# First raw-Bass version of the field-pair projection kernel: PSUM step plan, four-engine semaphore protocol and host-side weight packing

A Trainium2 kernel in raw Bass, reviewed for correctness before it was run.

## The reference

~~~python
import numpy as np
import jax
import jax.numpy as jnp
def _softmax(x, axis=-1):
    return jax.nn.softmax(x, axis=axis)
def _gelu(x):
    return jax.nn.gelu(x, approximate=True)
def _silu(x):
    return jax.nn.silu(x)
def _sigmoid(x):
    return jax.nn.sigmoid(x)
def _layernorm(x, axis=-1, eps=1e-05):
    m = jnp.mean(x, axis=axis, keepdims=True)
    v = jnp.var(x, axis=axis, keepdims=True)
    return (x - m) / jnp.sqrt(v + eps)
def _scatter_add(tgt, idx, src, axis=0):
    return tgt.at[idx].add(src)
def _segment_sum(src, seg, n):
    return jax.ops.segment_sum(src, seg, n)
kernel_name = 'mk_rec_standalone_d1_rec_r8_19b5a3'
def setup_inputs(seed: int=0):
    np.random.seed(seed)
    _w = jnp.asarray
    def _rec_inputs():
        import jax
        import jax.numpy as jnp
        _rk = jax.random.key(seed)
        r_x = 7.22013e-05 + 1.00017 * jax.random.normal(jax.random.fold_in(_rk, 1), (2048, 32, 64), jnp.float32)
        return r_x
    r_x = _rec_inputs()
    def _L0_rec_setup():
        import jax, jax.numpy as jnp
        import numpy as np
        from itertools import combinations
        NUM_FIELDS = 32
        INPUT_DIM = 64
        BATCH = 512
        PAIRS = np.array(list(combinations(range(NUM_FIELDS), 2)), dtype=np.int32)
        key = jax.random.key(seed)
        k1, k2 = jax.random.split(key)
        x = jax.random.normal(k1, (BATCH, NUM_FIELDS, INPUT_DIM), dtype=jnp.float32)
        W = jax.random.normal(k2, (PAIRS.shape[0], INPUT_DIM, INPUT_DIM), dtype=jnp.float32) * 0.05
        return {'x': x, 'W': W}
    _L0_rec_all = _L0_rec_setup()
    _L0_rec_in = {k: v for k, v in _L0_rec_all.items() if k in ('W',)}
    del _L0_rec_all
    return {'r_x': r_x, 'L0_rec_W': _L0_rec_in['W']}
def reference(r_x, L0_rec_W):
    import jax
    import jax.numpy as jnp
    def _L0_rec_ref(x, W):
        import jax, jax.numpy as jnp
        import numpy as np
        from itertools import combinations
        NUM_FIELDS = 32
        INPUT_DIM = 64
        BATCH = 512
        PAIRS = np.array(list(combinations(range(NUM_FIELDS), 2)), dtype=np.int32)
        pi = jnp.asarray(PAIRS[:, 0])
        pj = jnp.asarray(PAIRS[:, 1])
        xi = x[:, pi, :]
        xj = x[:, pj, :]
        proj = jnp.einsum('bpd,pod->bpo', xi, W)
        return proj * xj
    y = _L0_rec_ref(r_x, L0_rec_W)
    return y
_drawn_inputs = setup_inputs
def setup_inputs(seed=0):
    import zlib
    import numpy as np
    out = dict(_drawn_inputs(seed))
    spreads = {}
    factors = {}
    for name, (base, spread) in spreads.items():
        noise = np.random.default_rng([zlib.crc32(name.encode()), seed]).standard_normal(out[name].shape)
        drawn = base * np.exp(spread * noise) if base else spread * noise
        out[name] = jnp.asarray(drawn.astype(out[name].dtype))
    for name, factor in factors.items():
        out[name] = (out[name] * factor).astype(out[name].dtype)
    return out
~~~

## The kernel

A first version; none has passed the check yet.

The kernel computes, for all 496 field pairs, the projection of x_i through W[pair] and multiplies it by x_j, over 16 batch tiles of 128 rows. Even and odd fields occupy the lower and upper 64 contraction rows, so two K=64 matmuls can run side by side on the array into separate PSUM banks. All weights stay in SBUF. Activations are double buffered, PSUM is split into two buffers of two halves, and products are staged in five slots from which each group of pairs is stored in one wide DMA.

~~~python
from contextlib import ExitStack
import concourse.bass as bass
from concourse import mybir
F32 = mybir.dt.float32
ALU = mybir.AluOpType
P = 128
BANK = 512
HALF_BUF = 2 * BANK
PSUM_BUFS = 2
SLOTS = 5
def pair_index(i, j, fields):
    return i * (2 * fields - i - 1) // 2 + (j - i - 1)
def plan(fields, dim):
    fit = HALF_BUF // dim
    m_groups = [[m] for m in range(8)] + [[8, 9], [10, 11, 12, 13, 14, 15]]
    groups = []
    for ms in m_groups:
        steps = []
        held = None
        for m in ms:
            i = 2 * m
            length = fields - 1 - i
            n_steps = -(-length // fit)
            if n_steps == 1 and held is not None and held + length <= fit:
                held += length
                steps[-1][0].append((i, i + 1, length))
                if length > 1:
                    steps[-1][1].append((i + 1, i + 2, length - 1))
                continue
            done = [0, 0]
            for s in range(n_steps):
                segs = []
                for h in range(2):
                    total = length - h
                    upto = -(-total * (s + 1) // n_steps)
                    segs.append([(i + h, i + h + 1 + done[h], upto - done[h])])
                    done[h] = upto
                steps.append(segs)
            held = length if n_steps == 1 else None
        first = pair_index(2 * ms[0], 2 * ms[0] + 1, fields)
        last_m = ms[-1]
        end = pair_index(2 * last_m + 2, 2 * last_m + 3, fields) if 2 * last_m + 3 < fields \
            else fields * (fields - 1) // 2
        groups.append((ms, steps, first, end))
    return groups
def w_column(i, fields):
    return sum(fields - 1 - 2 * m for m in range(i // 2))
def field_pair_project(nc, x, xt, wt, out, fields, dim):
    batch = x.shape[0]
    tiles = batch // P
    groups = plan(fields, dim)
    n_groups = len(groups)
    steps_per_tile = sum(len(g[1]) for g in groups)
    loops = tiles // 2
    uses_per_loop = 2 * steps_per_tile // PSUM_BUFS
    slot_uses_per_loop = 2 * n_groups // SLOTS
    slot_pairs = max(end - first for _, _, first, end in groups)
    assert n_groups % SLOTS == 0 and tiles % 2 == 0
    with ExitStack() as ctx:
        def sb(name, shape):
            return ctx.enter_context(nc.sbuf_tensor(name, shape, F32))
        def sem(name):
            return ctx.enter_context(nc.semaphore(name))
        w_sb = sb("w_sb", [P, wt.shape[1]])
        x_sb = [sb(f"x_sb{h}", [P, fields * dim]) for h in range(2)]
        xt_sb = [sb(f"xt_sb{h}", [P, fields // 2, P]) for h in range(2)]
        staged = [sb(f"staged{s}", [P, slot_pairs * dim]) for s in range(SLOTS)]
        proj = [[ctx.enter_context(nc.psum_tensor(f"proj{b}_{h}", [P, HALF_BUF], F32)) for h in range(2)]
                for b in range(PSUM_BUFS)]
        w_loaded = [sem(f"w_loaded{g}") for g in range(n_groups)]
        x_loaded = [sem(f"x_loaded{h}") for h in range(2)]
        xt_loaded = [sem(f"xt_loaded{h}") for h in range(2)]
        projected = [[sem(f"projected{b}_{h}") for h in range(2)] for b in range(PSUM_BUFS)]
        scaled = [[sem(f"scaled{b}_{h}") for h in range(2)] for b in range(PSUM_BUFS)]
        stored = [sem(f"stored{s}") for s in range(SLOTS)]
        block = ctx.enter_context(nc.Block())
        @block.scalar
        def _(act):
            w_edges = [w_column(2 * g[0][0], fields) * dim for g in groups] + [wt.shape[1]]
            act.dma_start(xt_sb[0][:], xt[0]).then_inc(xt_loaded[0], 16)
            for g in range(n_groups):
                act.dma_start(w_sb[:, w_edges[g]:w_edges[g + 1]],
                              wt[:, w_edges[g]:w_edges[g + 1]]).then_inc(w_loaded[g], 16)
                if g == 0:
                    act.dma_start(x_sb[0][:], x[0:P, :]).then_inc(x_loaded[0], 16)
            act.dma_start(xt_sb[1][:], xt[1]).then_inc(xt_loaded[1], 16)
            act.dma_start(x_sb[1][:], x[P:2 * P, :]).then_inc(x_loaded[1], 16)
            with act.Fori(1, loops) as t:
                for h in range(2):
                    last = (h + 1) * steps_per_tile - 1
                    buf, use = last % PSUM_BUFS, last // PSUM_BUFS
                    for half in range(2):
                        act.wait_ge(projected[buf][half], uses_per_loop * (t - 1) + use + 1)
                    act.dma_start(xt_sb[h][:], xt[bass.ds(2 * t + h, 1), :, :, :].rearrange("a p m b -> p (a m) b")
                                  ).then_inc(xt_loaded[h], 16)
                    for half in range(2):
                        act.wait_ge(scaled[buf][half], uses_per_loop * (t - 1) + use + 1)
                    act.dma_start(x_sb[h][:], x[bass.ds((2 * t + h) * P, P), :]).then_inc(x_loaded[h], 16)
        @block.tensor
        def _(pe):
            with pe.Fori(0, loops) as t:
                count = 0
                for h in range(2):
                    pe.wait_ge(xt_loaded[h], 16 * t + 16)
                    for g, (_, steps, _, _) in enumerate(groups):
                        if h == 0:
                            pe.wait_ge(w_loaded[g], 16)
                        for k, step in enumerate(steps):
                            buf, use = count % PSUM_BUFS, count // PSUM_BUFS
                            work = [[], []]
                            for half, segs in enumerate(step):
                                at = 0
                                for i, j0, n in segs:
                                    col = (w_column(i, fields) + j0 - i - 1) * dim
                                    left = n * dim
                                    while left:
                                        w = min(left, BANK - at % BANK)
                                        work[half].append((i, at, col, w))
                                        at, col, left = at + w, col + w, left - w
                            for half in range(2):
                                pe.wait_ge(scaled[buf][half], uses_per_loop * t + use)
                            for n in range(max(len(work[0]), len(work[1]))):
                                for half in range(2):
                                    if n >= len(work[half]):
                                        continue
                                    i, at, col, w = work[half][n]
                                    rows = slice(half * dim, (half + 1) * dim)
                                    mm = nc.tensor.matmul(proj[buf][half][:, at:at + w],
                                                          xt_sb[h][rows, i // 2, :], w_sb[rows, col:col + w],
                                                          start=True, stop=True)
                                    if n == len(work[half]) - 1:
                                        mm.then_inc(projected[buf][half], 1)
                            count += 1
        @block.vector
        def _(dve):
            with dve.Fori(0, loops) as t:
                count = 0
                slot_use = 0
                for h in range(2):
                    dve.wait_ge(x_loaded[h], 16 * t + 16)
                    for g, (_, steps, first, _) in enumerate(groups):
                        slot, slot_use = (h * n_groups + g) % SLOTS, (h * n_groups + g) // SLOTS
                        dve.wait_ge(stored[slot], 16 * slot_uses_per_loop * t + 16 * slot_use)
                        for k, step in enumerate(steps):
                            buf, use = count % PSUM_BUFS, count // PSUM_BUFS
                            for half, segs in enumerate(step):
                                dve.wait_ge(projected[buf][half], uses_per_loop * t + use + 1)
                                at = 0
                                for i, j0, n in segs:
                                    to = (pair_index(i, j0, fields) - first) * dim
                                    mul = nc.vector.tensor_tensor(
                                        staged[slot][:, to:to + n * dim], proj[buf][half][:, at:at + n * dim],
                                        x_sb[h][:, j0 * dim:(j0 + n) * dim], ALU.mult)
                                    at += n * dim
                                mul.then_inc(scaled[buf][half], 1)
                            count += 1
        @block.sync
        def _(sp):
            with sp.Fori(0, loops) as t:
                count = 0
                for h in range(2):
                    for g, (_, steps, first, end) in enumerate(groups):
                        slot = (h * n_groups + g) % SLOTS
                        count += len(steps)
                        buf, use = (count - 1) % PSUM_BUFS, (count - 1) // PSUM_BUFS
                        for half in range(2):
                            sp.wait_ge(scaled[buf][half], uses_per_loop * t + use + 1)
                        sp.dma_start(out[bass.ds((2 * t + h) * P, P), first * dim:end * dim],
                                     staged[slot][:, 0:(end - first) * dim]).then_inc(stored[slot], 16)
            for s in range(SLOTS):
                sp.wait_ge(stored[s], 16 * slot_uses_per_loop * loops)
def kernel(r_x, L0_rec_W):
    import numpy as np
    import concourse.bacc as bacc
    from concourse.bass_utils import run_bass_kernel_spmd
    batch, fields, dim = r_x.shape
    pairs = L0_rec_W.shape[0]
    xt = np.ascontiguousarray(np.asarray(r_x).reshape(batch // P, P, fields // 2, 2, dim).transpose(0, 3, 4, 2, 1)
                              ).reshape(batch // P, P, fields // 2, P)
    by_pair = np.asarray(L0_rec_W).transpose(2, 0, 1)
    width = w_column(fields, fields)
    wt = np.zeros((2, dim, width, dim), by_pair.dtype)
    for i in range(fields - 1):
        n = fields - 1 - i
        p = pair_index(i, i + 1, fields)
        c = w_column(i, fields)
        wt[i % 2, :, c:c + n] = by_pair[:, p:p + n]
    arrays = {
        "x_dram": np.ascontiguousarray(r_x).reshape(batch, fields * dim),
        "xt_dram": xt,
        "wt_dram": wt.reshape(P, width * dim),
    }
    nc = bacc.Bacc("TRN2", target_bir_lowering=False, num_devices=1)
    aps = [nc.dram_tensor(n, a.shape, F32, kind="ExternalInput").ap() for n, a in arrays.items()]
    out = nc.dram_tensor("out_dram", (batch, pairs * dim), F32, kind="ExternalOutput").ap()
    field_pair_project(nc, *aps, out, fields, dim)
    r = run_bass_kernel_spmd(nc, [arrays], core_ids=[0])
    return r.results[0]["out_dram"].reshape(batch, pairs, dim)
~~~

## The check

The check is the build for the chip, then a run in the instruction-level simulator with its race detector on. The run must end, and the outputs must be finite and agree with the reference within bounds. The ways it can end:

A. it passes
B. a data race: two accesses to the same memory (SBUF, PSUM or DRAM) that nothing orders, a PSUM bank conflict among them
C. a semaphore race: a wait that different increments can meet, or an increment or clear that is not ordered with a wait and can change what the wait sees
D. deadlock or hang: instructions wait on each other for ever, whether the build finds the cycle, the simulator stops, or the run times out
E. NaN or inf turns up in an output or on the way
F. wrong values: finite, but they differ from the reference by more than the check allows
G. a read of memory that was never written or still holds another tile's data, or an access out of bounds
H. the build refuses the kernel: no space, an operand or instruction that the hardware rules do not allow, or a check of the builder such as low-precision accumulation
I. the chip stops the program with an error

## The review, before the run

**Plan.** `fit` is 16 pairs. Lengths for m=0..15 are 31, 29, ..., 1.
- Groups 0–7 take two steps each and group 8 takes two.
- Group 9 takes three steps: {10}, {11,12} with 9+7=16, and {13,14,15} with 5+3+1=9.
- `steps_per_tile` is therefore 21, and one loop trip has 42 steps, so `uses_per_loop` = 21 is exact.
- Ten groups over five slots give `slot_uses_per_loop` = 4, also exact.
- Every step has work in both halves. The last has (27,28,4) and (29,30,2) in half 1, so `mul` and the final `mm` always exist.

**Space.** The weights take 64 KiB per partition, x and xt take 16 KiB each, and staging takes 5 × 66 × 256 B = 82.5 KiB. The total is 178.5 KiB, which fits. PSUM uses four tensors of two banks, exactly all eight.

**PSUM.** PE waits `scaled[buf][half] >= 21t+use` for both halves before writing. DVE waits `projected[buf][half] >= 21t+use+1` before reading.
- The halves lie in different banks, so DVE can read half 0 while PE still writes half 1.
- Row tile 0 writes only `proj[b][0]` and row tile 64 only `proj[b][1]`, so two row tiles never meet in one bank.
- `w = min(left, BANK - at % BANK)` keeps each matmul inside a bank. In step {11,12} the pieces are 512, 64 and 448.
- Two `start=True` matmuls share that last bank. The Trainium skill's PSUM page says the flag clears written bits and not data, and nothing accumulates here, so the first piece survives.

**Activations.** Tile h ends at step 20 (buf 0, use 10) or step 41 (buf 1, use 20).
- ScalarE's `last` formula gives the same numbers, with `uses_per_loop * (t - 1)` for the previous trip.
- `xt_sb[h]` is reloaded after both `projected` waits, and `x_sb[h]` after both `scaled` waits.
- A second load on `x_loaded[h]` or `xt_loaded[h]` is issued only after a consumer waited for the first, so no two in-flight DMAs share a semaphore.

**Staging.** DVE waits `stored[slot] >= 64t + 16*slot_use` before overwriting a slot.
- SP waits for both halves of the group's last step. DVE is in order, so earlier steps and earlier segments of that group are complete by then.
- A slot's next store cannot be issued before its previous one finished.
- The final wait is 16·4·8 = 512, which matches 32 stores per slot.

**Deadlock.** All initial loads are issued without waits. ScalarE's loop has seven trips, for tiles 2 to 15. Loading a tile needs only the previous use of its buffer, and stores need only DVE. No cycle was found.

**Weights.** Ten separate `w_loaded` semaphores cover contiguous column ranges with edges at `w_column(2*ms[0])`. PE waits for each before its first use. The zero padding in the odd half is never read.

**Indices and layout.** `xt` row = parity·64 + d, column = batch row. `wt` row = parity·64 + d, column = (pair column)·64 + o. Contraction is therefore over d, as in `bpd,pod->bpo`. DVE multiplies by `x_sb[h][:, j0*dim:...]`, which is x_j. Group ranges cover all 496 pairs, for example 0..61 for group 0 and 66 pairs for group 9. Every staged column that is stored has been written.

**Operand rules and numerics.** Everything is fp32. `tensor_tensor` has one PSUM input and one SBUF input and writes SBUF. The stationary and moving operands start on the same partition, 0 or 64. Moving width is at most 512.

**Least trusted place.** `rearrange("a p m b -> p (a m) b")` merges a dimension of size 1 and stride 262144 with m of stride 128. Those strides do not chain, so the build depends on unit dimensions being dropped. Register expressions in `wait_ge` and two-bank PSUM tensors are lesser builder risks. If they build, the addresses are right.

Chances: A 0.77, B 0.05, C 0.03, D 0.03, E 0.01, F 0.02, G 0.01, H 0.07, I 0.01.

Forecast: A

## The result

The version passed the check.

## Why

The check passed, so the build, the order of accesses and the values all held. There is no earlier try and no run with a part left out. The reasons below come from the code, and the slips are not run.

**PSUM reuse.** PE waits `pe.wait_ge(scaled[buf][half], uses_per_loop * t + use)` for both halves before it writes. DVE waits `projected[buf][half]` for `uses_per_loop * t + use + 1` before it reads. A tile has 21 steps, so a trip has 42 over two buffers, and 21 uses per buffer is exact. No assert guards this division. With two buffers and two tiles per trip the division is exact whatever the plan. Four buffers under the same 42-step plan, which would also need 16 banks at this half size, would give `42 // 4` = 10 and lose two steps per trip, so later waits on buffers 0 and 1 would be met too early.

**Banks.** Each `proj[b][h]` is 4 KiB per partition, which is two banks, and the four tensors fill all eight. Half 0 always uses rows 0–63 and half 1 rows 64–127, each with its own tensors. Two row tiles therefore never write one bank, and DVE can read half 0 while PE finishes half 1. `w = min(left, BANK - at % BANK)` splits fields 22 and 24 into 512, 64 and 448 columns. Without `at % BANK`, the piece starting at column 576 would still fit, and no other piece of this plan would change. For the 9-pair segment, `min(left, BANK)` would also give 512 and 64, so the term is a guard that this plan does not exercise.

**Activation reload.** ScalarE waits for `projected` before reloading `xt_sb[h]` and for `scaled` before reloading `x_sb[h]`. The thresholds are 11 on buffer 0 and 21 on buffer 1, plus 21 per earlier trip. Using `projected` for `x_sb` as well would let the load overwrite x while DVE was still multiplying.

The `t - 1` matters too. In code order, ScalarE's wait stands before its load of `xt_sb[0]` for tile 2, and PE's `pe.wait_ge(xt_loaded[h], 16 * t + 16)` stands before its work on that tile. With `t` in place of `t - 1`, ScalarE at t = 1 would wait for PE to finish tile 2, while PE waited for the load that ScalarE had not issued. That would hang.

**Staging.** Ten groups over five slots give four uses per trip, so DVE's `16 * slot_uses_per_loop * t + 16 * slot_use` counts completed stores exactly. SP waits for both halves of a group's last step. The earlier multiplies of that group precede it on the same in-order engine. Waiting on half 0 alone would let the store read half 1's columns while they were being written.

**DMA semaphores.** Each weight slice has its own `w_loaded[g]`. Each x and xt buffer has one load in flight at a time. One shared weight semaphore would let a wait be met by partial increments of several loads, as the Trainium skill's page "DMA: Bandwidth & Descriptors" describes.

**Layout.** Host packing puts parity·64 + d on the rows of both `xt` and `wt`, so the contraction is over d. Column `w_column(i, fields) + j0 - i - 1` selects the pair, and DVE multiplies by x_j.

**What is not settled.** The pass shows that `.rearrange("a p m b -> p (a m) b")` is accepted with its unit dimension. It does not show by which rule. It also says nothing of the error margin or of speed.

## On a chip

The store relies on earlier VectorE writes having landed when the last multiply of the group raises `scaled`; for the step just before a group's last one the code gives no other order, and no measurement shown covers exactly that case. The matching assumption on TensorE is supported: the page "TensorE: Matmul & The Clock Gate" reports matmuls completing in program order. That page measures overlap for K=32 row tiles; nothing shown measures it for these two K=64 fp32 tiles, nor the fp32 error on silicon.

## The review in hindsight

The forecast of A was right. What decided it was counting the protocol with real numbers: 21 steps per tile, 42 per trip, last uses 10 and 20 for the reloads, 64 per trip for each slot and 512 at the end. Those figures support the race, semaphore and deadlock arguments for every trip.

The bank argument was equally concrete: "two row tiles never meet in one bank" follows from half 0 and half 1 owning separate tensors.

The place named as least trusted, the merge of `a` and `m`, was a fair doubt about the builder, and the build accepted it. The review also separated that doubt from correctness by noting that the addresses are right if it builds.

One step was thinner than the rest. "DVE is in order, so earlier steps and earlier segments of that group are complete by then" treats in-order execution as completion of the earlier writes without naming support for it. The race detector accepted it here.

## What to carry to other kernels

When a rotating buffer is counted across loop trips, check that uses per trip divide exactly by the number of buffers, and look for the assert that says so; here the slots have one and the PSUM buffers do not. For each reload, ask which engines read the buffer and check that the reload waits for the last read of each, with the trip offset worked out for the first trip of the loop. Give each DMA that may be in flight at once its own semaphore, since the skill's DMA page says partial increments of two transfers can together meet a wait.
